# A change to a kernel

A Trainium2 kernel in raw Bass. Each change is traced through the code before it is run; then its result is given, and at the end why.

## The inputs

The reference program's inputs, by name, type and shape:

~~~text
L0_attn_a_x: float32 [4, 512, 256]
L0_attn_a_Wq: float32 [256, 1280]
L0_attn_a_Wdkv: float32 [256, 64]
L0_attn_a_Wkr: float32 [256, 64]
L0_attn_a_Wukv: float32 [64, 512]
L0_attn_a_Wo: float32 [256, 256]
L0_attn_b_residual: float32 [2, 256, 256]
L0_attn_b_W_in: float32 [256, 1344]
L0_attn_b_conv_w: float32 [768, 4]
L0_attn_b_conv_b: float32 [768]
L0_attn_b_A_log: float32 [64]
L0_attn_b_D: float32 [64]
L0_attn_b_dt_bias: float32 [64]
L0_attn_b_norm_w: float32 [512]
L0_attn_b_W_out: float32 [512, 256]
L0_attn_b_mup_vector: float32 [1344]
L0_ffn_W1: float32 [8, 256, 512]
L0_ffn_b1: float32 [8, 512]
L0_ffn_W2: float32 [8, 512, 512]
L0_ffn_b2: float32 [8, 512]
L0_ffn_W3: float32 [8, 512, 256]
L0_ffn_b3: float32 [8, 256]
L0_ffn_Wg: float32 [256, 8]
L0_ffn_bg: float32 [8]
~~~

## The kernel

This version passes the check below. Parts that the changes do not touch are left out, as marked.

~~~python
import itertools
from contextlib import ExitStack
import numpy as np
import concourse.bass as bass
from concourse import mybir
F32 = mybir.dt.float32
F16 = mybir.dt.float16
BF16 = mybir.dt.bfloat16
I32 = mybir.dt.int32
ALU = mybir.AluOpType
ACT = mybir.ActivationFunctionType
AX = mybir.AxisListType
ds = bass.ds
P = 128
B, S, D = 4, 512, 256
NT = B * S // P
# ... lines 17 to 34 left out
class Tensors:
    def __init__(self, nc, ctx, stage):
        self.nc, self.ctx, self.stage, self.sems = nc, ctx, stage, []
    def sb(self, name, shape, dt=F32):
        return self.ctx.enter_context(self.nc.sbuf_tensor(f"{self.stage}_{name}", shape, dt))
    def banks(self, n=8):
        return [self.ctx.enter_context(self.nc.psum_tensor(f"{self.stage}_bank{i}", [P, 512], F32)) for i in range(n)]
    def slab(self, name, size):
        self.sb(name + "_fit", [P, (-self.nc.sbuf_base) % 32 // 4 + 8])
        at = self.nc.sbuf_base + (-self.nc.sbuf_base) % 32
# ... lines 45 to 48 left out
    def sem(self, name):
        self.sems.append(self.ctx.enter_context(self.nc.semaphore(f"{self.stage}_{name}")))
        return self.sems[-1]
# ... lines 52 to 64 left out
def wait_alone(eng, sem, value, passed):
    eng.wait_ge(sem, value)
    eng.sem_inc(passed, 1)
class Chain:
    def __init__(self, eng, sem, passed=None):
        self.eng, self.sem, self.passed, self.base, self.n = eng, sem, passed, 0, 0
    def __call__(self, ins):
# ... lines 72 to 75 left out
        else:
            wait_alone(self.eng, self.sem, self.base + self.n, self.passed)
# ... lines 78 to 106 left out
def layer_norm_stage(nc, stage, X, XTh, XTl, identf, make_alongside):
    G = NT // TB
    with ExitStack() as ctx:
# ... lines 110 to 123 left out
        def _(dve):
            link = Chain(dve, ordered)
            def statistics(g):
# ... lines 127 to 132 left out
                dve.tensor_scalar(mv[:, tiles_of(g), 1], mv[:, tiles_of(g), 1], EPS, None, ALU.add).then_inc(var_ready, 1)
# ... lines 134 to 190 left out
        def _(pe):
            for g in range(G):
# ... lines 193 to 196 left out
                for k in range(KD):
                    for i in range(TB):
                        ins = pe.transpose(bank[g % 2 * KD + k][:, i * P:(i + 1) * P], ring[:, g % 2, i, k * P:(k + 1) * P],
                                           identf[:, :])
# ... lines 201 to 207 left out
def constants_stage(nc, x, cos, sin, X, identf, identb, upper_neg, cosT, sinT):
    with ExitStack() as ctx:
# ... lines 210 to 219 left out
        def _(pool):
            pool.memset(identf[:, :], 0.0).then_inc(cleared, 1)
            pool.memset(upper_neg[:, :], 0.0).then_inc(cleared, 1)
            pool.wait_ge(cleared, 2)
            pool.affine_select(out=identf[:, :], in_=identf[:, :], compare_op=ALU.not_equal, fill=1.0, base=0,
# ... lines 225 to 228 left out
            pool.tensor_copy(identb[:, :], identf[:, :]).then_inc(made, 1)
            pool.wait_ge(made, 3)
def attention_stage(nc, X, XTh, XTl, weights, identf, identb, upper_neg, cosT, sinT, ffn_w, split_w, nope, xn_rows):
# ... lines 232 to 235 left out
    with ExitStack() as ctx:
# ... lines 237 to 255 left out
        sem = t.sem
# ... lines 257 to 264 left out
        passed, zeros_made, rows_cleared, ones_made = sem("passed"), sem("zeros_made"), sem("rows_cleared"), sem("ones_made")
# ... lines 266 to 282 left out
        nth = {job: n for n, job in enumerate(done)}
        nth_second = {job: n for n, job in enumerate(j for j in done if j[0] != "lat")}
        turn = {job: n for n, job in enumerate(j for j in done if j[0] in ("pair", "kr"))}
# ... lines 286 to 293 left out
        def _(sp):
# ... lines 295 to 304 left out
            def put_nope(job):
# ... lines 306 to 309 left out
                for x, part in enumerate((qnh, qnl) if what == "qn" else (knh, knl)):
                    sp.dma_start(nope[what == "kn", x, :, :].rearrange("(t p) n -> p t n", p=P), part[:, :, :]).then_inc(nope_out[what], 16)
            def get_nope(job, half):
# ... lines 313 to 317 left out
                for r, x in enumerate((0, 0, 1) if what == "qn" else (0, 1, 0)):
# ... lines 319 to 322 left out
            def get_keys(b, half):
                heads = slice(half * NH // 2, (half + 1) * NH // 2)
                sp.wait_ge(rope_low, turn["kr", b] + 1)
                sp.dma_start(KB[0:DR, heads, :], krl[:, :].unsqueeze(1).broadcast_to([DR, NH // 2, S])).then_inc(nope_in[half], 16)
            def assemble(pr):
# ... lines 328 to 331 left out
                for x in range(2):
                    rows = slice(x * DR, (x + 1) * DR)
                    sp.dma_start(Q[0:DR, 2 * p + x, :, :], pair[rows, pr % 2, 0, :].unsqueeze(1).broadcast_to([DR, 2, S])
# ... lines 335 to 375 left out
        def _(pe):
# ... lines 377 to 387 left out
            def turn_output(b, k):
                for i in range(TB):
                    ins = pe.transpose(bank[k][:, i * P:(i + 1) * P], O[:, b % 2, i, k * P:(k + 1) * P], identf[:, :])
# ... lines 391 to 471 left out
            def transpose_probs(g, c):
# ... lines 473 to 477 left out
                for j in range(n // P):
                    ins = pe.transpose(bk[:, j * P:(j + 1) * P], prob[:, g % 2, at + j * P:at + (j + 1) * P], identf[:, :])
# ... lines 480 to 594 left out
        def _(dve):
# ... lines 596 to 610 left out
            def outputs(g):
                at = g % 2 * 2 * P
                return bank[7][:, at:at + TB * 2 * (DH + 1)].rearrange("p (i x d) -> p i x d", x=2, d=DH + 1)
            def invert_sums(g):
                dve.wait_ge(out_ready, g + 1)
                dve.reciprocal(rinv[:, :].unsqueeze(2), outputs(g)[:, :, 0, DH:DH + 1]).then_inc(inverted, 1)
                dve.tensor_copy(both[:, :, :], outputs(g)[:, :, 1, 0:DH]).then_inc(inverted, 1)
                dve.wait_ge(inverted, 3 * g + 2)
                dve.tensor_tensor(both[:, :, :], outputs(g)[:, :, 0, 0:DH], both[:, :, :], ALU.add).then_inc(inverted, 1)
            def normalise(g):
                b, h = divmod(g, NH)
                dve.wait_ge(inverted, 3 * g + 3)
                dve.tensor_tensor(O[:, b % 2, :, h * DH:(h + 1) * DH], both[:, :, :],
                                  rinv[:, :].unsqueeze(2).broadcast_to([P, TB, DH]), ALU.mult).then_inc(out_copied, 1)
            def drain(job, x):
# ... lines 626 to 642 left out
                elif what == "op":
                    xt = X[:, n * TB + 2 * x:n * TB + 2 * x + 2, :].rearrange("p i d -> p (i d)")
                    ins = dve.tensor_tensor(xt, bank[x][:, :], xt, ALU.add)
# ... lines 646 to 694 left out
        def _(pool):
            def sum_rope(job):
# ... lines 697 to 700 left out
                wait_alone(pool, first_drained, nth[job] + 1, passed)
                wait_alone(pool, second_drained, nth_second[job] + 1, passed)
                if r >= 2:
                    wait_alone(pool, rope_high, r - 1, passed)
                pool.tensor_tensor(rope[:, r % 2, :], turned[:, r % 2, 0, :], turned[:, r % 2, 1, :], ALU.add).then_inc(summed, 1)
            def low_rope(job):
# ... lines 707 to 710 left out
                wait_alone(pool, rope_high, r + 1, passed)
                if what == "kr":
                    if n:
                        for half in range(2):
                            wait_alone(pool, nope_in[half], HALF_IN * n, passed)
# ... lines 716 to 719 left out
            def high_piece(n):
                wait_alone(pool, piece_in[n % 2], 16 * (n // 2 + 1), passed)
                if n >= 2:
                    wait_alone(pool, piece_out[n % 2], 16 * (n // 2), passed)
                pool.tensor_copy(halves[:, n % 2, 0, :], piece[:, n % 2, :]).then_inc(piece_high, 1)
            def low_piece(n):
                wait_alone(pool, piece_high, n + 1, passed)
# ... lines 727 to 739 left out
def ffn_stage(nc, stage, ins, X, split_w, xn_rows, y_rows, row_moves, c, out):
    G, C = NT // TB, UNITS
    PAIR = TOPK * NT
    identf = c["identf"]
    with ExitStack() as ctx:
        t = Tensors(nc, ctx, stage)
        sb, sem = t.sb, t.sem
# ... lines 747 to 759 left out
        XTh, XTl = (t.at(n, [P, 2, KD, S], F16, second + i * 2 * KD * S * 2) for i, n in enumerate(("XTh", "XTl")))
# ... lines 761 to 768 left out
        tile_start, before, ones = sb("tile_start", [P, NTILE]), sb("before", [P, P], BF16), sb("ones", [P, P], BF16)
# ... lines 770 to 783 left out
        gate, total = sb("gate", [P, TOPK, NT]), sb("total", [P, NT])
# ... lines 785 to 823 left out
        def _(sp):
            sp.dma_start(wg[:, :, :], ins["L0_ffn_Wg"].rearrange("(k p) n -> p k n", p=P)).then_inc(loaded, 16)
            sp.dma_start(bg[:, :], ins["L0_ffn_bg"].unsqueeze(0).broadcast_to([P, NE])).then_inc(loaded, 16)
# ... lines 827 to 833 left out
            sp.dma_start(b3b[:, :, :], ins["L0_ffn_b3"].unsqueeze(0).broadcast_to([P, NE, D])).then_inc(biases, 16)
# ... lines 835 to 853 left out
        def _(pool):
# ... lines 855 to 900 left out
            for at, g in enumerate(BY_POOL):
                pool.wait_ge(weighed, at + 1)
                x = X[:, g * TB:(g + 1) * TB, :]
                pool.tensor_tensor(x, x, back[:, G + g, :, :], ALU.add).then_inc(summed, 1)
        @block.tensor
        def _(pe):
            def turn(g):
# ... lines 908 to 911 left out
                for k in range(KD):
                    for i in range(TB):
                        ins_ = pe.transpose(bank[g % 2 * KD + k][:, i * P:(i + 1) * P], XN[:, g * TB + i, k * P:(k + 1) * P],
                                            identf[:, :])
# ... lines 916 to 942 left out
            def transpose_in(j, par):
                pe.wait_ge(xs_loaded[par], 16 * units_of(j, par))
                for k in range(KD):
                    for a in range(units(j)):
                        at = k * width(j) + a * P
                        ins_ = pe.transpose(bank[0][:, at:at + P], xs[:, par, a, k * P:(k + 1) * P], identf[:, :])
# ... lines 949 to 1001 left out
        def _(act):
# ... lines 1003 to 1056 left out
            for g in BY_POOL:
                act.wait_ge(back_loaded[G + g], 16)
                for n in range(TB):
                    ins_ = act.activation(back[:, G + g, n, :], back[:, G + g, n, :], ACT.Copy,
                                          scale=gate[:, 1, g * TB + n:g * TB + n + 1])
# ... lines 1062 to 1069 left out
        def _(dve):
            link = Chain(dve, ordered)
            def statistics(g):
# ... lines 1073 to 1079 left out
                dve.tensor_scalar(mv[:, tiles_of, 1], mv[:, tiles_of, 1], EPS, None, ALU.add).then_inc(var_ready, 1)
# ... lines 1081 to 1110 left out
            wide = lambda a: a.unsqueeze(2).broadcast_to(grid)
            both_k = lambda a: a.unsqueeze(1).broadcast_to(two)
            dve.wait_ge(loaded, 32)
            dve.wait_ge(logits_ready, G)
            link(dve.tensor_tensor(logit[:, :, :], bank[4][:, 0:NT * NE].rearrange("p (n e) -> p n e", e=NE),
                                   bg[:, :].unsqueeze(1).broadcast_to(grid), ALU.add))
# ... lines 1117 to 1123 left out
            link(dve.scalar_tensor_tensor(rest[:, :, :], mask[:, 0, :, :], -1e30, logit[:, :, :], ALU.mult, ALU.add))
# ... lines 1125 to 1129 left out
            dve.tensor_tensor(both[:, :, :], mask[:, 0, :, :], mask[:, 1, :, :], ALU.add).then_inc(both_ready, 1)
# ... lines 1131 to 1134 left out
            link(dve.tensor_tensor_scan(flat(running), flat(keep), flat(counts), 0.0, ALU.mult, ALU.add))
            link(dve.tensor_scalar(filled_i[:, :], running[:, :, NT - 1], float(P - 1), None, ALU.add))
# ... lines 1137 to 1141 left out
            link(dve.tensor_tensor_scan(both_sizes(ends), both_sizes(apart), both_sizes(sizes), 0.0, ALU.mult, ALU.add))
            dve.tensor_tensor(running[:, :, :], running[:, :, :], counts[:, :, :], ALU.subtract)
            link(dve.scalar_tensor_tensor(ends[:, 1, :], ends[:, 0, NE - 1:NE].broadcast_to([P, NE]), float(WIDE * ST), ends[:, 1, :],
                                          ALU.max, ALU.add))
            link(dve.tensor_tensor(begin[:, :, :], ends[:, :, :], sizes[:, :, :], ALU.subtract))
            dve.tensor_tensor(jump[:, :], begin[:, 1, :], ends[:, 0, :], ALU.subtract)
            link(dve.tensor_tensor(running[:, :, :], running[:, :, :], begin[:, 0, :].unsqueeze(2).broadcast_to([P, NE, NT]), ALU.add))
            dve.wait_ge(ranks_ready, 2)
            link(dve.tensor_tensor(where[:, :, :], bank[5][:, 0:NT * NE].rearrange("p (n e) -> p n e", e=NE),
                                   running[:, :, :].rearrange("p e n -> p n e"), ALU.add))
            per_expert = lambda a: a.unsqueeze(1).broadcast_to(grid)
            link(dve.tensor_tensor(same[:, :, :], where[:, :, :], per_expert(ends[:, 0, :]), ALU.is_ge))
            link(dve.tensor_tensor(same[:, :, :], same[:, :, :], per_expert(jump[:, :]), ALU.mult))
            link(dve.tensor_tensor(where[:, :, :], where[:, :, :], same[:, :, :], ALU.add))
            link(dve.tensor_tensor(picked[:, :, :, :], mask[:, :, :, :], both_k(where[:, :, :]), ALU.mult))
            link(dve.tensor_reduce(slot_f[:, :].rearrange("p (k n) -> p k n", k=TOPK), picked[:, :, :, :], AX.X, ALU.add))
# ... lines 1158 to 1161 left out
            dve.tensor_tensor(at_col[:, :, :], cols16[:, :].unsqueeze(1).broadcast_to([P, PAIR, C]),
                              col_f[:, :].unsqueeze(2).broadcast_to([P, PAIR, C]), ALU.is_equal)
            link(dve.scalar_tensor_tensor(row_f[:, :], col_f[:, :], -float(P), slot_f[:, :], ALU.mult, ALU.add))
# ... lines 1165 to 1168 left out
            link(dve.tensor_tensor(past[:, :, :], tile_start[:, :].unsqueeze(2).broadcast_to(tiles_e),
                                   both_sizes(ends).unsqueeze(1).broadcast_to(tiles_e), ALU.is_ge))
            dve.wait_ge(index_ready, 1)
            dve.tensor_copy(from_rows[:, :], bank[7][:, 0:C]).then_inc(from_ready, 1)
            link(dve.tensor_reduce(tile_e[:, :], past[:, :, :], AX.X, ALU.add))
# ... lines 1174 to 1177 left out
            link(dve.tensor_tensor(place_f[:, :], second_f[:, :], bank[7][:, 0:C], ALU.add))
            link(dve.scalar_tensor_tensor(second_f[:, :], place_f[:, :], 0.0, spare_f[:, :], ALU.is_equal, ALU.mult))
            dve.tensor_tensor(to_rows[:, :], second_f[:, :], place_f[:, :], ALU.add).then_inc(to_ready, 1)
            dve.wait_ge(exp_ready, 1)
            dve.tensor_tensor(picked[:, :, :, :], mask[:, :, :, :], both_k(prob[:, :, :]), ALU.mult)
            link(dve.tensor_reduce(total[:, :], prob[:, :, :], AX.X, ALU.add))
            dve.reciprocal(total[:, :], total[:, :])
            link(dve.tensor_reduce(gate[:, :, :], picked[:, :, :, :], AX.X, ALU.add))
            link(dve.tensor_tensor(gate[:, :, :], gate[:, :, :], total[:, :].unsqueeze(1).broadcast_to([P, TOPK, NT]), ALU.mult))
# ... lines 1187 to 1201 left out
            def finish(j, par):
# ... lines 1203 to 1206 left out
                dve.tensor_tensor(y[:, par, 0:a, :], bank[5][:, 0:a * D].rearrange("p (a d) -> p a d", a=a),
                                  b3b[:, ds(e, 1), :].broadcast_to([P, a, D]), ALU.add).then_inc(y_ready, 1)
# ... lines 1209 to 1222 left out
            for at, (k, g) in enumerate(order):
# ... lines 1224 to 1228 left out
                for n in range(TB):
                    dve.scalar_tensor_tensor(X[:, g * TB + n, :], back[:, k * G + g, n, :], gate[:, k, g * TB + n:g * TB + n + 1],
                                             X[:, g * TB + n, :], ALU.mult, ALU.add).then_inc(added, 1)
SH, SP_, SS, SK = 64, 8, 128, 4
CH = 64
SD = SH * SP_
CONV = SD + 2 * SS
CB = CONV // P
PROJ = SD + CONV + SH
XB = SD // P
# ... lines 1239 to 1241 left out
class SsmWeights:
# ... lines 1243 to 1250 left out
    def sync(self, sp):
        ins, loaded = self.ins, self.loaded
        col = lambda name: ins["L0_attn_b_" + name].unsqueeze(1)
        sp.dma_start(self.w, ins["ssm_W_in"].rearrange("(k p) n -> p k n", p=P)).then_inc(self.w_loaded, 16)
        sp.dma_start(self.mup, ins["ssm_mup_vector"].unsqueeze(0).broadcast_to([P, PROJ])).then_inc(self.w_loaded, 16)
        for half in range(2):
            rows = slice(half * SH, (half + 1) * SH)
# ... lines 1258 to 1284 left out
def ssm_project_stage(nc, XTh, XTl, weights, outs, identf, b_rows):
    wih, wil, conv_w, conv_b, dt_bias, neg_a = weights[:-1]
    zs, skip, dtx, G, CT, FT, Etok, dec, piece = outs
    d_col = weights[-1]
    PAIRS = B // 2
    NC = PAIRS * S // CH
    ORDER = [XB, XB + 1] + list(range(XB))
    with ExitStack() as ctx:
        t = Tensors(nc, ctx, "proj")
        sb, sem = t.sb, t.sem
        taps = sb("taps", [P, 3, S])
        xc = sb("xc", [P, XB, S])
        bc = sb("bc", [P, S])
        wdh, wdl = sb("wdh", [P, KD, 3 * SH], F16), sb("wdl", [P, KD, 3 * SH], F16)
        hi16, lo16 = sb("hi16", [P, PAIRS, S], F16), sb("lo16", [P, PAIRS, S], F16)
        dtt = sb("dtt", [P, B, TB, SH])
# ... lines 1301 to 1304 left out
        three = lambda a, at: (a[:, last + at:last + at + 3, :].rearrange("p a n -> p (a n)").rearrange("p (c n) -> p c n", c=NC))
        u, e, dA, dT = two(zs, 0), two(zs, 2), two(zs, 2), two(skip, 0)
        suffix, ends, Ftok = [three(dtx, 0), three(skip, 1)], two(dtx, 0), starts[:, :]
        bank = t.banks()
        names = ("cleared wd_ready dt_psum dt_read dt_exp dt_u dt_done da_done ft_done suffix_done steps hi_done lo_done "
                 "conv_psum copied tapped silu z_psum z_done xt_psum xt_done b_psum b_done g_psum g_done "
                 "turn_psum turned pieces b_stored ordered pool_ordered passed").split()
# ... lines 1312 to 1314 left out
        half = lambda x: slice(x * CH, (x + 1) * CH)
        channels = identf[:, :].rearrange("p (g x n) -> p x g n", g=4, x=2)
        heads = identf[:, :].rearrange("p (b x h) -> p x b h", b=2, x=2)
        @block.tensor
        def _(pe):
# ... lines 1320 to 1323 left out
            for r in range(PAIRS):
                for bb in range(2):
                    b = 2 * r + bb
                    w = slice((1 - bb) * SH, (3 - bb) * SH)
# ... lines 1328 to 1339 left out
            def gate(b, c):
                pe.wait_ge(s["z_done"], b * XB + c + 1)
                for k in range(KD):
                    w = slice(c * P, (c + 1) * P)
                    ins = product3(pe, bank[3 + c % 2][:, :], (wih[:, k, w], wil[:, k, w]), (XTh[:, k, tok(b)], XTl[:, k, tok(b)]),
                                   k == 0, k == KD - 1)
                ins.then_inc(s["z_psum"], 1)
            def turn_b(b):
                pe.wait_ge(s["silu"], b * CB + 1)
                pe.wait_ge(s["g_done"], b + 1)
                for i in range(TB):
                    ins = pe.transpose(bank[7][:, i * P:(i + 1) * P], bc[:, i * P:(i + 1) * P], identf[:, :])
                ins.then_inc(s["b_psum"], 1)
            def multiply_g(b):
                pe.wait_ge(s["silu"], b * CB + 2)
                pe.wait_ge(s["b_done"], b + 1)
                for i in range(TB):
                    for par in range(2):
                        at = slice((2 * i + par) * CH, (2 * i + par + 1) * CH)
                        for x in range(2):
                            ins = pe.matmul(bank[7][half(x), at], bc[:, at], CT[:, b * TB + i, par * CH:(par + 1) * CH], start=True, stop=True)
                ins.then_inc(s["g_psum"], 1)
            def turn_x(b, late):
# ... lines 1363 to 1367 left out
                for i in (2 * late, 2 * late + 1):
                    pe.wait_ge(s["xt_done"], b * TB + i + 1)
                    for par in range(2):
                        for c in range(XB):
                            at = (par * XB + c) * CH
                            for x in range(2):
                                ins = pe.matmul(bank[5 + i % 2][half(x), at:at + CH], xc[:, c, i * P + par * CH:i * P + (par + 1) * CH],
                                                channels[:, x, :, :], start=True, stop=True)
                    ins.then_inc(s["xt_psum"], 1)
            def turn_by_heads(rows, before, chunks_read):
                pe.wait_ge(s["xt_done"], 2 + chunks_read)
                pe.wait_ge(s["turned"], before)
                for r in range(PAIRS):
                    for c in range(2 * TB):
                        for x in range(2):
                            ins = pe.matmul(bank[5 + r][half(x), c * CH:(c + 1) * CH], rows[:, r * S + c * CH:r * S + (c + 1) * CH],
                                            heads[:, x, :, :], start=True, stop=True)
                    ins.then_inc(s["turn_psum"], 1)
            def turn_carried():
                pe.wait_ge(s["turned"], PAIRS)
                for r in range(PAIRS):
                    for i in range(TB):
                        ins = pe.transpose(bank[5 + r][:, i * P:(i + 1) * P], FT[:, r, i * P:(i + 1) * P], identf[:, :])
                    ins.then_inc(s["turn_psum"], 1)
            def spread_ends(par):
                pe.wait_ge(s["turned"], (3 + par) * PAIRS)
                end = par * CH + CH - 1
                for r in range(PAIRS):
                    pe.matmul(bank[5 + r][:, :], identf[:, end:end + 1].broadcast_to([P, P]), Ftok[:, r * S:(r + 1) * S],
# ... lines 1397 to 1400 left out
            for b in range(B):
                for c in range(XB):
                    conv_block(b, c + 2)
                    gate(b, c)
# ... lines 1405 to 1429 left out
        def _(act):
# ... lines 1431 to 1459 left out
            def skipped(b, c):
# ... lines 1461 to 1465 left out
                act.activation(skip[:, b * XB + c, :], xc[:, c, :], ACT.Copy, scale=d_col[:, c:c + 1])
            def gate(b, i):
                act.wait_ge(s["z_psum"], b * TB + i + 1)
                if b == B - 1 and i == 0:
                    act.wait_ge(s["dt_done"], 1)
                if b == B - 1 and i == 2:
                    act.wait_ge(s["lo_done"], 1)
                    act.wait_ge(s["suffix_done"], 1)
                act.activation(zs[:, b * TB + i, :], bank[3 + i % 2][:, :], ACT.Silu).then_inc(s["z_done"], 1)
# ... lines 1475 to 1491 left out
            for N in range(NB):
# ... lines 1493 to 1502 left out
                if n < XB:
                    gate(b, n)
                if n == 0 and b:
                    skipped(b - 1, XB - 1)
# ... lines 1507 to 1533 left out
            skipped(B - 1, XB - 1)
# ... lines 1535 to 1538 left out
        def _(dve):
# ... lines 1540 to 1544 left out
            dve.tensor_copy(wdh[:, :, SH:2 * SH], wih[:, :, PROJ - SH:PROJ])
            dve.tensor_copy(wdl[:, :, SH:2 * SH], wil[:, :, PROJ - SH:PROJ]).then_inc(s["wd_ready"], 1)
            link(dve.memset(starts[:, :], 0.0))
            def sum_taps(b, n):
                dve.wait_ge(s["copied"], b * CB + n + 1)
                c, x, acc = ORDER[n], bank[n % 3], taps[:, n % 3, :]
                for back in range(1, SK):
                    w = conv_w[:, c, SK - 1 - back:SK - back]
                    ins = dve.scalar_tensor_tensor(acc[:, back:S], x[:, 0:S - back], w, acc[:, back:S], ALU.mult, ALU.add)
# ... lines 1554 to 1557 left out
            def softplus():
# ... lines 1559 to 1561 left out
                for term in LOG_SERIES[-2::-1]:
                    steps(dve.scalar_tensor_tensor(dT, dT, term, e, ALU.add, ALU.mult))
                    yield
                dve.wait_ge(s["dt_u"], 1)
                dve.tensor_tensor(dT, dT, u, ALU.add).then_inc(s["dt_done"], 1)
                yield
            def decays():
                first_steps = lambda a: a.rearrange("p (i n) -> p i n", n=CH)[:, :, 0:1]
# ... lines 1570 to 1574 left out
                dve.tensor_tensor_scan(FT[:, :, :].rearrange("p r n -> p (r n)"), dA, starts[:, :], 0.0, ALU.mult, ALU.add).then_inc(s["ft_done"], 1)
# ... lines 1576 to 1587 left out
        def _(pool):
            link = Chain(pool, s["pool_ordered"], s["passed"])
            pool.memset(suffix[0][:, :, CH - 1:], 1.0)
            wait_alone(pool, s["da_done"], 1, s["passed"])
            wait_alone(pool, s["turn_psum"], PAIRS, s["passed"])
            pool.memset(suffix[1][:, :, CH - 1:], 1.0)
            link(pool.tensor_copy(suffix[0][:, :, 0:CH - 1], dA.rearrange("p (c n) -> p c n", n=CH)[:, :, 1:CH]))
            for k in range(6):
                a, out = suffix[k % 2], suffix[1 - k % 2] if k < 5 else ends.rearrange("p (c n) -> p c n", n=CH)
                ins = pool.tensor_tensor(out[:, :, 0:CH], a[:, :, 0:CH], a[:, :, (1 << k):(1 << k) + CH], ALU.mult)
# ... lines 1598 to 1602 left out
            wait_alone(pool, s["turned"], PAIRS, s["passed"])
            def weigh(n):
                wait_alone(pool, s["xt_done"], n + 3, s["passed"])
                dt = dtt[:, :, :, :].rearrange("p b i h -> p (b i) h")[:, n, :]
                x = per_head(dtx[:, n, :])
                pool.tensor_tensor(x, x, dt.unsqueeze(2).broadcast_to([P, SH, SP_]), ALU.mult)
# ... lines 1609 to 1611 left out
        def _(sp):
# ... lines 1613 to 1615 left out
            def spread_halves(part, src):
                for r in range(PAIRS):
                    for bb in range(2):
                        sp.dma_start(piece[part * SH:(part + 1) * SH, 2 * r + bb, :], src[bb * SH:(bb + 1) * SH, r, :]).then_inc(s["pieces"], 16)
# ... lines 1620 to 1628 left out
def ssm_heads_stage(nc, ins, X, inputs, weights, identf, b_rows):
    zs, skip, dtx, G, CT, FT, Etok, dec, piece = inputs
    wo, ident8, picks, select, eps, windows = weights
    RING, WINDOWS, YB = 6, windows.shape[1], 3
    PAIRS_B, PAIRS_Q = SH // 2, SH // 2 // XB
    NP = B * PAIRS_B
    GROUP = 4 * SP_
    NC = 2 * TB
    with ExitStack() as ctx:
        t = Tensors(nc, ctx, "ssm")
        sb, sem = t.sb, t.sem
        L = sb("L", [P, RING - B // 2, S])
        slots = [L[:, n, :] for n in range(RING - B // 2)] + [FT[:, r, :] for r in range(B // 2)]
# ... lines 1642 to 1648 stand in the diff
        Y = ctx.enter_context(nc.psum_tensor("ssm_Y", [P, YB, NC, CH], F32))
        U = ctx.enter_context(nc.psum_tensor("ssm_U", [P, 2, S], F32))
        bank = t.banks(3)
# ... lines 1652 to 1660 stand in the diff
        loaded, hot_made, picks_made, more_picks = sem("loaded"), sem("hot_made"), sem("picks_made"), sem("more_picks")
        ident_made, cleared, eps_made, select_made = sem("ident_made"), sem("cleared"), sem("eps_made"), sem("select_made")
# ... lines 1663 to 1669 stand in the diff
        grown = U[:, :, 0:SD // 2].rearrange("p x (k n) -> p k x n", n=2 * SP_)
        by_halves = lambda a: a.rearrange("p (k x n) -> p k x n", x=2, n=2 * SP_)
        def place(m):
# ... lines 1673 to 1683 stand in the diff
        @block.sync
        def _(sp):
            def load_b(b):
                if b >= 2:
                    sp.wait_ge(upd_psum, (b - 1) * (NC - 1))
                for x in range(2):
                    sp.dma_start(Bt[half(x), b % 2, :, :], b_rows[b].rearrange("(c t) n -> t c n", t=CH)).then_inc(bt_loaded[b % 2], 16)
            load_b(0)
            sp.dma_start(wo[:, :, :], ins["ssm_W_out"].rearrange("(k p) n -> p k n", p=P)).then_inc(loaded, 16)
            sp.dma_start(norm_w[:, :], ins["ssm_norm_w"].rearrange("(c p) -> p c", p=P),
# ... lines 1694 to 1697 left out
        def _(pe):
            used = {"update": 0, "inter": 0, "decay": 0, "squares": 0, "output": 0}
            def third_free():
                pe.wait_ge(decay_kept, used["decay"])
                pe.wait_ge(ss_read, used["squares"])
                pe.wait_ge(added, used["output"])
            def fourth_free():
                pe.wait_ge(state_done, used["update"])
                pe.wait_ge(inter_read, used["inter"])
                pe.wait_ge(added, used["output"])
            def spread(p):
                b, m = divmod(p, PAIRS_B)
                if p >= 2:
                    pe.wait_ge(scan_done, p - 1)
                if p in (0, 4):
                    pe.wait_ge(picks_made, p // 4 + 1)
                if p == SH // 4:
                    pe.wait_ge(more_picks, 1)
                q, group, h = place(m)
                pe.matmul(bank[p % 2][:, :], picks[:, q * PAIRS_Q + group * 2 + h, :], piece[:, b, :], start=True, stop=True).then_inc(bc_ready, 1)
            def multiply(p):
# ... lines 1719 to 1726 stand in the diff
                    for n in range(2):
# ... lines 1728 to 1734 stand in the diff
                if c == 0:
                    pe.wait_ge(bt_loaded[b % 2], (b // 2 + 1) * 32)
                pe.wait_ge(edtx_done, b * TB + i + 1)
                fourth_free()
                for x in range(2):
                    ins = pe.matmul(U[:, x, 0:SD // 2], Bt[half(x), b % 2, c, :], edtx[half(x), (b * TB + i) % 2, par, :], start=True, stop=True)
                ins.then_inc(upd_psum, 1)
                used["update"] += 1
            def carry(b, q):
# ... lines 1744 to 1747 left out
                pe.matmul(bank[2][:, :], select[:, b % 2 * XB + q, :], FTh[:, b // 2, :], start=True, stop=False)
                pe.matmul(bank[2][:, :], select[:, b % 2 * XB + q, :], FTl[:, b // 2, :], start=False, stop=True).then_inc(decay_psum, 1)
                pe.wait_ge(state_done, (NC - 1) * (b + 1))
                fourth_free()
                for c in range(NC - 1):
                    i, par = divmod(c + 1, 2)
                    ins = pe.matmul(U[:, 1, c * CH:(c + 1) * CH], states[:, c, q * P:(q + 1) * P],
                                    CT[:, b * TB + i, par * CH:(par + 1) * CH], start=True, stop=True)
# ... lines 1756 to 1761 stand in the diff
                third_free()
                for i in range(TB):
                    ins = pe.matmul(bank[2][:, i:i + 1], square[:, b * XB + q, i * P:(i + 1) * P], ones[:, :], start=True, stop=True)
                ins.then_inc(ss_psum, 1)
                used["squares"] += 1
            def project(b, i):
                pe.wait_ge(wo_scaled, 1)
                pe.wait_ge(gated, b * XB + XB)
                if i % 2 == 0:
                    third_free() if i == 0 else fourth_free()
                for c in range(XB):
                    ins = pe.matmul((bank[2] if i < 2 else U[:, 1, :])[:, i % 2 * D:(i % 2 + 1) * D], skip[:, b * XB + c, i * P:(i + 1) * P],
                                    wo[:, c, :], start=c == 0, stop=c == XB - 1)
                ins.then_inc(out_psum, 1)
            spread(0)
            spread(1)
# ... lines 1778 to 1791 stand in the diff
                if p - TB in outputs:
                    used["output"] += 2
        @block.scalar
        def _(act):
            def window(p):
                b, m = divmod(p, PAIRS_B)
                if p >= WINDOWS:
                    act.wait_ge(y_done, (p - WINDOWS) // 2 + 1)
                q, group, h = place(m)
                at = (q * PAIRS_Q + group * 2 + h) * SP_
                chunks = dtx[:, b * TB:(b + 1) * TB, :].rearrange("p i (a d) -> p (i a) d", a=2)
                for x in range(2):
                    ins = act.activation(windows[half(x), p % WINDOWS, :, (2 * x + h) * SP_:(2 * x + h + 1) * SP_],
                                         chunks[half(x), :, at:at + SP_], ACT.Copy)
                ins.then_inc(window_done, 1)
            def keep_decay(b, q):
# ... lines 1808 to 1814 stand in the diff
                act.wait_ge(gated, n + 1)
                act.activation(square[:, n, :], skip[:, n, :], ACT.Square).then_inc(sq_done, 1)
            def root(b):
                act.wait_ge(eps_made, 1)
                act.wait_ge(ss_read, (b + 1) * XB)
                if b:
                    act.wait_ge(rstd_done, b)
                act.activation(sd[:, :], ssum[:, :], ACT.Sqrt, scale=1.0 / SD, bias=eps[:, :]).then_inc(sd_done, 1)
# ... lines 1823 to 1825 left out
            act.wait_ge(hot_made, 1)
            act.activation(pick(SH // 4, SH // 2), hot(SH // 4, SH // 2), ACT.Copy, scale=UNSCALE).then_inc(more_picks, 1)
            act.activation(FTh[:, :, :], FT[:, :, :], ACT.Copy, scale=1.0 / UNSCALE).then_inc(ft_high, 1)
            for p in range(LAST):
                if WINDOWS <= p < NP:
                    window(p)
                if p == 2:
                    for bb in range(2):
                        for x in range(2):
                            at = bb * SH + x * SH // 2
                            ins = act.activation(
                                select[:, bb * XB:(bb + 1) * XB, :].rearrange("p q (g x h r) -> p x (q g) h r", x=2, h=2, r=SP_)[:, x, :, :, :],
                                identf[:, at:at + SH // 2].rearrange("p (k h) -> p k h", h=2).unsqueeze(3).broadcast_to([P, 16, 2, SP_]),
                                ACT.Copy, scale=UNSCALE)
# ... lines 1840 to 1852 stand in the diff
                rows = slice(par * CH, (par + 1) * CH)
                dve.tensor_copy(ident8[rows, :].rearrange("p (c n) -> p c n", n=CH),
                                identf[rows, rows].unsqueeze(1).broadcast_to([CH, 2 * TB, CH])).then_inc(ident_made, 1)
            dve.tensor_scalar(pick(4, SH // 4), hot(4, SH // 4), UNSCALE, None, ALU.mult).then_inc(picks_made, 1)
            dve.memset(ones[:, :], 1.0).then_inc(ones_done, 1)
            dve.memset(ssum[:, :], 0.0).then_inc(sum_cleared, 1)
            dve.wait_ge(ident_made, 2)
# ... lines 1860 to 1862 left out
            def scale_out_weights():
                dve.wait_ge(loaded, 32)
                for c in range(XB):
                    last = dve.tensor_scalar(wo[:, c, :], wo[:, c, :], norm_w[:, c:c + 1], None, ALU.mult)
                last.then_inc(wo_scaled, 1)
            def scan(p):
                dve.wait_ge(bc_ready, p + 1)
                if p >= RING:
                    dve.wait_ge(y_done, (p - RING) // 2 + 1)
                dve.tensor_tensor_scan(slots[p % RING], bank[p % 2][:, :], ident8[:, :], 0.0, ALU.mult,
                                       ALU.add).then_inc(scan_done, 1)
            def fade(b, c):
                v = b * (NC - 1) + c
# ... lines 1876 to 1878 left out
            def take_update(b, c):
                v = b * (NC - 1) + c
                dve.wait_ge(upd_psum, v + 1)
                if c == 0:
                    if b:
                        dve.wait_ge(inter_psum, b * XB)
                    dve.tensor_copy(by_halves(states[:, 0, :]), grown).then_inc(state_done, 1)
                else:
                    dve.wait_ge(faded, b * (NC - 2) + c)
                    dve.tensor_tensor(by_halves(states[:, c, :]), by_halves(states[:, c, :]), grown, ALU.add).then_inc(state_done, 1)
            def read_inter(b, q):
                n = b * XB + q
# ... lines 1891 to 1901 stand in the diff
                dve.wait_ge(sum_cleared, b + 1)
                if q:
                    dve.wait_ge(ss_read, n)
                dve.tensor_tensor(ssum[:, :], ssum[:, :], bank[2][:, 0:TB], ALU.add).then_inc(ss_read, 1)
            def invert_root(b):
                dve.wait_ge(sd_done, b + 1)
                if b:
# ... lines 1909 to 1911 left out
            def add_output(b, half):
                dve.wait_ge(rstd_done, b + 1)
                dve.wait_ge(out_psum, TB * b + 2 * half + 2)
                for i in range(2):
                    at = 2 * half + i
                    x = X[:, b * TB + at, :]
                    ins = dve.scalar_tensor_tensor(x, (bank[2] if half == 0 else U[:, 1, :])[:, i * D:(i + 1) * D], rstd[:, at:at + 1], x, ALU.mult, ALU.add)
                ins.then_inc(added, 1)
            for p in range(LAST):
                if p < NP:
                    scan(p)
                if p == 3:
                    split_decays()
                if p == 5:
                    scale_out_weights()
                if p - 1 in updates:
                    take_update(*updates[p - 1])
                if p in updates and updates[p][1]:
                    fade(*updates[p])
# ... lines 1931 to 1945 stand in the diff
                b = p // PAIRS_B
                wait_alone(pool, scan_done, p + 1, passed)
                pool.tensor_tensor(slots[p % RING], slots[p % RING], G[:, b, :], ALU.mult).then_inc(mult_done, 1)
            def weigh(b, i):
                n = b * TB + i
                if n >= 2:
# ... lines 1952 to 1965 stand in the diff
            weigh(0, 1)
            for p in range(LAST):
                if p < NP:
                    mult(p)
                if p + 2 in updates and updates[p + 2][1] % 2 == 0:
# ... lines 1971 to 1980 stand in the diff
        inputs = (t.sb("zs", [P, B * XB, S]), t.sb("skip", [P, B * XB, S]), t.sb("dtx", [P, NT, SD]),
                  t.sb("G", [P, B, S]), t.sb("CT", [P, NT, P]),
                  t.sb("FT", [P, B // 2, S]), t.sb("Etok", [P, B, TB, SH]), t.sb("dec", [P, B, 2 * TB - 1, SH]),
                  t.sb("piece", [2 * SH, B, S], F16))
        with ExitStack() as inner:
            t = Tensors(nc, inner, "ssmi")
            XTh, XTl = t.sb("XTh", [P, KD, B * S], F16), t.sb("XTl", [P, KD, B * S], F16)
            weights = (t.sb("wih", [P, KD, PROJ], F16), t.sb("wil", [P, KD, PROJ], F16), t.sb("conv_w", [P, CB, SK]),
                       t.sb("conv_b", [P, CB]), t.sb("dt_bias", [P, 1]), t.sb("neg_a", [P, 1]), t.sb("d_col", [P, XB]))
            scratch = inputs[0][:, 0:NT // 2, :].rearrange("p a n -> p (a n)")
            layer_norm_stage(nc, "ln2", X, XTh, XTl, c["identf"], lambda t: SsmWeights(t, ins, scratch, *weights))
            ssm_project_stage(nc, XTh, XTl, weights, inputs, c["identf"], b_rows)
        t = Tensors(nc, ctx, "ssmh")
        weights = (t.sb("wo", [P, XB, D]), t.sb("ident8", [P, S]), t.sb("picks", [P, SH // 2, P], F16),
                   t.sb("select", [P, 2 * XB, P], F16), t.sb("eps", [P, 1]), t.sb("windows", [P, 4, 2 * TB, 4 * SP_]))
        ssm_heads_stage(nc, ins, X, inputs, weights, c["identf"], b_rows)
def attention_layer(nc, ins, X, c, ffn_w, split_w, nope, xn_rows):
    with ExitStack() as ctx:
# ... lines 1999 to 2001 left out
        constants_stage(nc, ins["x"], ins["cos"], ins["sin"], X, c["identf"], identb, upper_neg, cosT, sinT)
# ... lines 2003 to 2010 left out
        layer_norm_stage(nc, "ln0", X, XTh, XTl, c["identf"], lambda t: SplitWeights(t, parts))
        attention_stage(nc, X, XTh, XTl, (wr, wt, wx, wu, wo), c["identf"], identb, upper_neg, cosT, sinT, ffn_w,
                        split_w, nope, xn_rows)
def build(nc, ins, out):
    with ExitStack() as ctx:
        t = Tensors(nc, ctx, "main")
        X = t.sb("X", [P, NT, D])
        c = {"identf": t.sb("identf", [P, P])}
# ... lines 2019 to 2024 left out
        nope = nc.dram_tensor("nope", [2, 2, NH * DH, S], F16, kind="Internal").ap()
# ... lines 2026 to 2035 left out
def attention_weights(Wq, Wdkv, Wkr, Wukv):
# ... lines 2037 to 2041 left out
    mixed = np.concatenate([nope, Wdkv, Wkr, Wkr, swap(Wkr), swap(Wkr)], axis=1)
    up = Wukv.reshape(LAT, NH, 2, DH).transpose(0, 2, 1, 3).reshape(LAT, 2 * NH * DH)
    return {"att_turned": turned, "att_mixed": mixed, "att_up": up}
def ssm_weights(W_in, conv_w, conv_b, D, norm_w, W_out, mup_vector):
    W_in, conv_w, conv_b, D, norm_w, W_out, mup_vector = (np.asarray(w) for w in (W_in, conv_w, conv_b, D, norm_w, W_out, mup_vector))
# ... lines 2047 to 2049 left out
    return {"ssm_W_in": W_in[:, proj], "ssm_mup_vector": mup_vector[proj], "ssm_conv_w": conv_w[conv], "ssm_conv_b": conv_b[conv],
            "ssm_d": np.repeat(D, SP_)[rows], "ssm_norm_w": norm_w[rows], "ssm_W_out": W_out[rows]}
# ... lines 2052 to 2055 left out
def kernel(**inputs):
# ... lines 2057 to 2061 left out
    arrays |= ssm_weights(*(inputs[f"L0_attn_b_{n}"] for n in ("W_in", "conv_w", "conv_b", "D", "norm_w", "W_out", "mup_vector")))
# ... lines 2063 to 2073 left out
~~~

## The check

Each version is built for the chip and then run in the instruction-level simulator with its race detector on. The run must end, and the outputs must be finite and agree with the reference within bounds. A version can fail by a data race, a semaphore race, a deadlock, NaN or inf, wrong values, a read of memory that it has not written, or a refusal by the build. The simulator fills memory that was never written with NaN and refuses most reads of bytes that still belong to an earlier tile.

## Change 1, to the kernel above

~~~diff
--- before.py
+++ after.py
@@ -1642,7 +1642,7 @@
         Bt = sb("Bt", [P, 2, NC, P])
         edtx, states = sb("edtx", [P, 2, 2, SD // 2]), sb("states", [P, NC - 1, SD])
         carried = sb("carried", [P, S - CH])
-        norm_w, one_hot = sb("norm_w", [P, XB]), sb("one_hot", [P, SH])
+        norm_w, one_hot = sb("norm_w", [P, XB]), carried[:, 0:SH]
         FTh, FTl = sb("FTh", [P, B // 2, S], F16), sb("FTl", [P, B // 2, S], F16)
         square, ones = zs, sb("ones", [P, 1])
         ssum, sd, rstd = sb("ssum", [P, TB]), sb("sd", [P, TB]), sb("rstd", [P, TB])
@@ -1652,9 +1652,10 @@
         bc_ready, scan_done, mult_done, window_done, y_done = (sem(n) for n in ("bc_ready", "scan_done", "mult_done",
                                                                                 "window_done", "y_done"))
         edtx_done, upd_psum, faded, state_done = (sem(n) for n in ("edtx_done", "upd_psum", "faded", "state_done"))
-        decay_psum, decay_kept, inter_psum, inter_read, mixed = (sem(n) for n in ("decay_psum", "decay_kept", "inter_psum",
-                                                                                  "inter_read", "mixed"))
-        y_read, gated, sq_done, ss_psum, ss_read = (sem(n) for n in ("y_read", "gated", "sq_done", "ss_psum", "ss_read"))
+        decay_psum, decay_kept, inter_psum, inter_read, skip_added = (sem(n) for n in ("decay_psum", "decay_kept", "inter_psum",
+                                                                                  "inter_read", "skip_added"))
+        carried_added = sem("carried_added")
+        gated, sq_done, ss_psum, ss_read = (sem(n) for n in ("gated", "sq_done", "ss_psum", "ss_read"))
         sd_done, rstd_done, out_psum, added = (sem(n) for n in ("sd_done", "rstd_done", "out_psum", "added"))
         ones_done, sum_cleared, passed = sem("ones_done"), sem("sum_cleared"), sem("passed")
         bt_loaded = [sem(f"bt_loaded{i}") for i in range(2)]
@@ -1663,7 +1664,7 @@
         ft_high, ft_low, wo_scaled = sem("ft_high"), sem("ft_low"), sem("wo_scaled")
         block = t.block()
         pick = lambda h0, h1: picks[:, h0:h1, :].rearrange("p h (a n) -> p h a n", a=2)
-        hot = lambda h0, h1: (one_hot[:, :].rearrange("p (a h) -> p h a", a=2)[:, h0:h1, :].unsqueeze(3)
+        hot = lambda h0, h1: (one_hot.rearrange("p (a h) -> p h a", a=2)[:, h0:h1, :].unsqueeze(3)
                               .broadcast_to([P, h1 - h0, 2, CH]))
         per_head = lambda a: a.rearrange("p (h q) -> p h q", q=SP_)
         wide = lambda a: a.unsqueeze(2).broadcast_to([P, SH, SP_])
@@ -1673,11 +1674,13 @@
             q, at = divmod(m, PAIRS_Q)
             return q, at // 4 * 2 + at % 2, at // 2 % 2
         updates = {c: (0, c) for c in range(NC - 1)}
-        inters = {8 + 2 * q: (0, q) for q in range(XB)}
+        inters = {at: (0, q) for q, at in enumerate((8, 11, 14, 16))}
         for b in range(1, B):
-            updates |= {PAIRS_B * (b - 1) + 17 + 2 * c: (b, c) for c in range(NC - 1)}
-            inters |= {PAIRS_B * b + 2 * q - 1: (b, q) for q in range(XB)}
-        finishes = {PAIRS_B * b + at: (b, q) for b in range(B) for q, at in enumerate((12, 20, 28, 36) if b + 1 < B else (12, 20, 28, 35))}
+            updates |= {PAIRS_B * (b - 1) + 16 + 2 * c: (b, c) for c in range(NC - 1)}
+            inters |= {PAIRS_B * b + at: (b, q) for q, at in enumerate((-2, 2, 6, 10))}
+        finishes = {PAIRS_B * b + at: (b, q) for b in range(B)
+                    for q, at in enumerate((13 if b == 0 else 11, 19, 27, 35 if b + 1 < B else 34))}
+        opens = {0: 0, 1: 1, 4: 2, 14: 3} | {PAIRS_Q * (n - 2) + 4: n for n in range(XB, B * XB)}
         outputs = {PAIRS_B * b + (42 if b + 1 < B else 41): b for b in range(B)}
         LAST = NP + 16
         half = lambda x: slice(x * CH, (x + 1) * CH)
@@ -1719,8 +1722,6 @@
                 b, m = divmod(p, PAIRS_B)
                 q, _, h = place(m)
                 at = b * XB + q
-                if m % PAIRS_Q == 0 and at >= YB:
-                    pe.wait_ge(y_read, at - YB + 1)
                 pe.wait_ge(window_done, p + 2)
                 pe.wait_ge(mult_done, p + 2)
                 for c in range(NC):
@@ -1728,7 +1729,7 @@
                         group = place(m + n)[1]
                         ins = pe.matmul(Y[group * GROUP:(group + 1) * GROUP, at % YB, c, :],
                                         windows[:, (p + n) % WINDOWS, c, :],
-                                        slots[(p + n) % RING][:, c * CH:(c + 1) * CH], start=h == 0 and c == 0, stop=h == 1 and c == NC - 1)
+                                        slots[(p + n) % RING][:, c * CH:(c + 1) * CH], start=False, stop=at > 0 and m % PAIRS_Q == PAIRS_Q - 2 and c == NC - 1)
                 ins.then_inc(y_done, 1)
             def update(b, c):
                 i, par = divmod(c, 2)
@@ -1756,6 +1757,16 @@
                 ins.then_inc(inter_psum, 1)
                 used["decay"] += 1
                 used["inter"] += 1
+            def open_block(n):
+                if n >= YB:
+                    pe.wait_ge(gated, n - YB + 1)
+                pe.matmul(Y[:, n % YB, :, :].rearrange("p c n -> p (c n)"), identf[:, :], skip[:, n, :], start=True,
+                          stop=False).then_inc(skip_added, 1)
+            def add_carried(b, q):
+                n = b * XB + q
+                pe.wait_ge(inter_read, n + 1)
+                pe.matmul(Y[:, n % YB, 1:, :].rearrange("p c n -> p (c n)"), identf[:, :], carried[:, :], start=False,
+                          stop=n == 0).then_inc(carried_added, 1)
             def sum_squares(b, q):
                 pe.wait_ge(ones_done, 1)
                 pe.wait_ge(sq_done, b * XB + q + 1)
@@ -1778,14 +1789,18 @@
             for p in range(LAST):
                 if p + 2 < NP:
                     spread(p + 2)
-                if 4 <= p <= NP + 2 and p % 2 == 0:
-                    multiply(p - 4)
+                if p in opens:
+                    open_block(opens[p])
+                if 3 <= p <= NP + 1 and p % 2:
+                    multiply(p - 3)
                 if p in updates:
                     update(*updates[p])
                 if p in inters:
                     carry(*inters[p])
-                if p - 3 in finishes:
-                    sum_squares(*finishes[p - 3])
+                if p - 3 in inters:
+                    add_carried(*inters[p - 3])
+                if p - 4 in finishes:
+                    sum_squares(*finishes[p - 4])
                 for i in range(TB):
                     if p - 1 - i in outputs:
                         project(outputs[p - 1 - i], i)
@@ -1808,7 +1823,7 @@
                 n = b * XB + q
                 act.wait_ge(decay_psum, n + 1)
                 if n:
-                    act.wait_ge(mixed, n)
+                    act.wait_ge(carried_added, n)
                 act.activation(carried[:, :], bank[2][:, CH:], ACT.Copy).then_inc(decay_kept, 1)
             def square_up(b, q):
                 n = b * XB + q
@@ -1840,13 +1855,13 @@
                     ins.then_inc(select_made, 1)
                 if p in inters:
                     keep_decay(*inters[p])
-                if p - 2 in finishes:
-                    square_up(*finishes[p - 2])
+                if p - 1 in finishes:
+                    square_up(*finishes[p - 1])
                 if p in outputs:
                     root(outputs[p])
         @block.vector
         def _(dve):
-            dve.tensor_tensor(one_hot[:, :], identf[:, 0:SH], identf[:, SH:], ALU.add).then_inc(hot_made, 1)
+            dve.tensor_tensor(one_hot, identf[:, 0:SH], identf[:, SH:], ALU.add).then_inc(hot_made, 1)
             dve.wait_ge(hot_made, 1)
             dve.tensor_scalar(pick(0, 4), hot(0, 4), UNSCALE, None, ALU.mult).then_inc(picks_made, 1)
             for par in range(2):
@@ -1891,11 +1906,11 @@
                 dve.wait_ge(inter_psum, n + 1)
                 dve.wait_ge(decay_kept, n + 1)
                 dve.tensor_tensor(carried[:, :], U[:, 1, 0:S - CH], carried[:, :], ALU.mult).then_inc(inter_read, 1)
-            def read_block(b, q):
+            def gate_block(b, q):
                 n = b * XB + q
                 dve.wait_ge(y_done, (b * PAIRS_B + (q + 1) * PAIRS_Q) // 2)
-                dve.wait_ge(mixed, n + 1)
-                dve.tensor_tensor(skip[:, n, :], Y[:, n % YB, :, :].rearrange("p c n -> p (c n)"), skip[:, n, :], ALU.add).then_inc(y_read, 1)
+                dve.wait_ge(carried_added, n + 1)
+                dve.tensor_tensor(skip[:, n, :], Y[:, n % YB, :, :].rearrange("p c n -> p (c n)"), zs[:, n, :], ALU.mult).then_inc(gated, 1)
             def read_squares(b, q):
                 n = b * XB + q
                 dve.wait_ge(ss_psum, n + 1)
@@ -1931,15 +1946,15 @@
                 if p - 2 in inters:
                     read_inter(*inters[p - 2])
                 if p in finishes:
-                    read_block(*finishes[p])
-                if p - 5 in finishes:
-                    read_squares(*finishes[p - 5])
+                    gate_block(*finishes[p])
+                if p - 6 in finishes:
+                    read_squares(*finishes[p - 6])
                 if p - 1 in outputs:
                     invert_root(outputs[p - 1])
-                if p - 4 in outputs:
-                    add_output(outputs[p - 4], 0)
-                if p - 6 in outputs:
-                    add_output(outputs[p - 6], 1)
+                if p - 3 in outputs:
+                    add_output(outputs[p - 3], 0)
+                if p - 5 in outputs:
+                    add_output(outputs[p - 5], 1)
         @block.gpsimd
         def _(pool):
             def mult(p):
@@ -1952,14 +1967,6 @@
                     wait_alone(pool, upd_psum, min((n - 2) // TB * (NC - 1) + 2 * ((n - 2) % TB) + 2, ((n - 2) // TB + 1) * (NC - 1)), passed)
                 pool.tensor_tensor(per_head(edtx[:, n % 2, :, :].rearrange("p a d -> p (a d)")), per_head(dtx[:, n, :]), wide(Etok[:, b, i, :]),
                                    ALU.mult).then_inc(edtx_done, 1)
-            def mix(b, q):
-                n = b * XB + q
-                wait_alone(pool, inter_read, n + 1, passed)
-                pool.tensor_tensor(skip[:, n, CH:], skip[:, n, CH:], carried[:, :], ALU.add).then_inc(mixed, 1)
-            def gate(b, q):
-                n = b * XB + q
-                wait_alone(pool, y_read, n + 1, passed)
-                pool.tensor_tensor(skip[:, n, :], skip[:, n, :], zs[:, n, :], ALU.mult).then_inc(gated, 1)
             pool.memset(windows[:, :, :, :], 0.0).then_inc(cleared, 1)
             pool.memset(eps[:, :], EPS).then_inc(eps_made, 1)
             weigh(0, 0)
@@ -1971,10 +1978,6 @@
                     b, c = updates[p + 2]
                     if (b, c) != (0, 0) and (b, c) != (0, 2):
                         weigh(b, c // 2)
-                if p - 3 in inters:
-                    mix(*inters[p - 3])
-                if p - 1 in finishes:
-                    gate(*finishes[p - 1])
 def ssm_layer(nc, ins, X, c, b_rows):
     with ExitStack() as ctx:
         t = Tensors(nc, ctx, "ssml")
~~~

### Trace

1. Hunks, in order.
 - `one_hot` becomes `carried[:, 0:SH]`, a view instead of its own tensor.
 - `mixed` and `y_read` go; `skip_added` and `carried_added` come.
 - `hot` drops its `[:, :]`.
 - `inters` for b = 0 moves from 8, 10, 12, 14 to 8, 11, 14, 16. Updates for b ≥ 1 move from 17 + 2c to 16 + 2c. `finishes` moves and `opens` is new.
 - `multiply` loses its `y_read` wait and uses `start=False`, with a new `stop`.
 - New on TensorE: `open_block` (identity × skip into a Y bank, start) and `add_carried` (identity × carried into columns 64 to 511 of Y).
 - The TensorE loop: multiply one trip earlier on odd p, opens, add_carried at inters + 3, sum_squares at finishes + 4.
 - ScalarE: `keep_decay` waits on `carried_added`; `square_up` runs one trip after a finish.
 - VectorE: `gate_block` multiplies Y by zs into skip; later offsets shift.
 - GpSimd loses `mix` and `gate`.

2. Constants. SH = 64, so PAIRS_B = 32. XB = 512 / 128 = 4 and PAIRS_Q = 8. TB = 4, so NC = 8 and NC - 1 = 7. NP = 128, LAST = 144, YB = 3. `identity × skip` covers 512 fp32 columns, exactly one bank. `Y[:, n % YB, 1:, :]` is 448 columns, the width of `carried`.

3. Can `keep_decay(0, 0)` overwrite `one_hot` while it is still read? VectorE reads it for `pick(0, 4)` and `pick(4, SH // 4)`. TensorE waits for both through `picks_made` in `spread(4)`, at p = 2. The write to `carried` waits on `decay_psum`, raised by TensorE at p = 8. The printed ScalarE read stands before its loop on the same queue, and TensorE's `multiply(4)` at p = 7 waits `window_done` ≥ 6, which a later activation of that queue raises in the loop. No harm is visible here.

4. Is each Y bank opened before anything adds to it, and only after its last reader?
 - Block 0 opens at p = 0, multiplies run at p = 3 to 9, and carried is added at 11. Block 1 opens at 1, with multiplies from 11.
 - Block 3 reuses bank 0 at p = 14 and waits `gated` ≥ 1, raised by VectorE at 13.
 - Block 7 opens at 44 and waits `gated` ≥ 5; finish (1, 0) is at 43, and its carried is added at 45.
 - Block 15 opens at 108, waits `gated` ≥ 13 (finish at 107), and its carried is added at 109.
 
 The PSUM page says a `first_mm` matmul clears the bits of the whole bank on the quadrants it writes and sets those of its columns. With the full-width open first, later start=False matmuls add to skip. That part holds together.

5. Do the stop flags matter? For `at > 0` only the last pair's c = 7 matmuls carry stop, into groups 2 and 3. The PSUM page says `last_mm` has no observable effect on hardware. Whether the simulator complains is not shown, so nothing rests on it.

6. Are the removed waits replaced? `gate_block` waits `carried_added` ≥ n + 1 and `y_done`. Both come after `open_block(n)` on TensorE, so the skip read precedes the overwrite. `square` is zs; ScalarE writes it after `gated`, which VectorE raises on reading zs. The `y_read` wait became the `gated` wait in `open_block`. These close.

7. Carry chain, first trips.
 - p = 8: `carry(0, 0)`; VectorE's `read_inter(0, 0)` at its p = 10.
 - p = 11: `carry(0, 1)` needs `decay_kept` ≥ 1 and `inter_read` ≥ 1; then `add_carried(0, 0)` gives `carried_added` = 1, which lets `keep_decay(0, 1)` go.
 - p = 14: `carry(0, 2)` needs `decay_kept` ≥ 2 and `inter_read` ≥ 2, both available; then `add_carried(0, 1)`.
 
 After p = 14, `inter_psum` reaches 3.

8. p = 16 needs care because two tables now meet there. `updates |= {PAIRS_B * (b - 1) + 16 + 2 * c: (b, c) ...}` gives updates[16] = (1, 0). `enumerate((8, 11, 14, 16))` gives inters[16] = (0, 3). TensorE's body says `if p in updates: update(...)` before `if p in inters: carry(...)`, so `update(1, 0)` is issued before `carry(0, 3)`. Does anything make that order circular?
 - `update(1, 0)`: its `fourth_free()` waits `state_done` ≥ 7 and `inter_read` ≥ 3, both attainable. It raises `upd_psum` to 8 and sets `used["update"]` to 8.
 - `carry(0, 3)`: the two decay matmuls, then `pe.wait_ge(state_done, (NC - 1) * (b + 1))` = 7, which is met. Then `fourth_free()`, whose first line is `pe.wait_ge(state_done, used["update"])` = 8.
 - The eighth `state_done` comes from `take_update(1, 0)` on VectorE at its p = 17. It takes the c == 0 branch: `if b: dve.wait_ge(inter_psum, b * XB)`, that is `inter_psum` ≥ 4.
 - `inter_psum` rises once per carry, by `ins.then_inc(inter_psum, 1)` after the inter matmuls. Its fourth increment is that of `carry(0, 3)`, which stands behind the `fourth_free` just described.

 TensorE needs state_done = 8 from VectorE; VectorE needs inter_psum = 4 from TensorE. Neither can advance.

9. Could another increment break the cycle? `state_done` is raised only in `take_update`, in order; seven come from b = 0. `inter_psum` stands only in `carry`, on the printed lines. Lines 1744 to 1747 at the head of `carry` are left out, but they precede the decay matmuls and cannot remove the later `fourth_free`. Before the change, `carry(0, 3)` ran at p = 14 and `update(1, 0)` at p = 17, so the wait could be met.

10. Do later batches have the same meeting? Updates for b = 2 start at 48, and the inters of b = 1 are 30, 34, 38, 42. For b = 3 they start at 80, after 62 to 74. Only the first batch collides.

11. Weighing. The aliasing of `one_hot`, the Y openings and the gating trace clean. The wait cycle at p = 16 depends on fixed queue order and counts, so it occurs on every schedule, before any output of this stage. The forecast is a hang with TensorE in `carry(0, 3)` and VectorE in `take_update(1, 0)`.

Verdict before the run: it deadlocks (chance of passing: 3 in 100).

### Result

The version deadlocked.

~~~text
DeadlockException: Deadlock detected!
simulate(): machine quiescent with 18 timeline(s) still parked — deadlock:
  core 0 I-16607: parked on SemWait { wait: SyncWait { sync_type: semaphore, id: 160, ant_name: Some("ssm_upd_psum"), wait_mode: sem_ge_imm, wait_value: Some(14), wait_reg: None }, receive_overhead_ns: 0 }
  core 0 I-16893: parked on SemWait { wait: SyncWait { sync_type: semaphore, id: 158, ant_name: Some("ssm_state_done"), wait_mode: sem_ge_imm, wait_value: Some(8), wait_reg: None }, receive_overhead_ns: 12 }
  core 0 I-18844: parked on SemWait { wait: SyncWait { sync_type: semaphore, id: 152, ant_name: Some("ssm_carried_added"), wait_mode: sem_ge_imm, wait_value: Some(3), wait_reg: None }, receive_overhead_ns: 8 }
[cut]
~~~

## Why change 1 failed

Another version passed the same check. Against the failing version:

~~~diff
--- before.py
+++ after.py
@@ -1674,7 +1674,7 @@
             q, at = divmod(m, PAIRS_Q)
             return q, at // 4 * 2 + at % 2, at // 2 % 2
         updates = {c: (0, c) for c in range(NC - 1)}
-        inters = {at: (0, q) for q, at in enumerate((8, 11, 14, 16))}
+        inters = {at: (0, q) for q, at in enumerate((7, 10, 13, 15))}
         for b in range(1, B):
             updates |= {PAIRS_B * (b - 1) + 16 + 2 * c: (b, c) for c in range(NC - 1)}
             inters |= {PAIRS_B * b + at: (b, q) for q, at in enumerate((-2, 2, 6, 10))}
@@ -1729,7 +1729,7 @@
                         group = place(m + n)[1]
                         ins = pe.matmul(Y[group * GROUP:(group + 1) * GROUP, at % YB, c, :],
                                         windows[:, (p + n) % WINDOWS, c, :],
-                                        slots[(p + n) % RING][:, c * CH:(c + 1) * CH], start=False, stop=at > 0 and m % PAIRS_Q == PAIRS_Q - 2 and c == NC - 1)
+                                        slots[(p + n) % RING][:, c * CH:(c + 1) * CH], start=False, stop=at > 0 and h == 1 and c == NC - 1)
                 ins.then_inc(y_done, 1)
             def update(b, c):
                 i, par = divmod(c, 2)
@@ -1791,14 +1791,14 @@
                     spread(p + 2)
                 if p in opens:
                     open_block(opens[p])
+                if p - 3 in inters:
+                    add_carried(*inters[p - 3])
                 if 3 <= p <= NP + 1 and p % 2:
                     multiply(p - 3)
                 if p in updates:
                     update(*updates[p])
                 if p in inters:
                     carry(*inters[p])
-                if p - 3 in inters:
-                    add_carried(*inters[p - 3])
                 if p - 4 in finishes:
                     sum_squares(*finishes[p - 4])
                 for i in range(TB):
@@ -1939,12 +1939,12 @@
                     split_decays()
                 if p == 5:
                     scale_out_weights()
+                if p - 2 in inters:
+                    read_inter(*inters[p - 2])
                 if p - 1 in updates:
                     take_update(*updates[p - 1])
                 if p in updates and updates[p][1]:
                     fade(*updates[p])
-                if p - 2 in inters:
-                    read_inter(*inters[p - 2])
                 if p in finishes:
                     gate_block(*finishes[p])
                 if p - 6 in finishes:
~~~

At p = 16 both `updates` and `inters` now name work. TensorE issues `update(1, 0)` first, which raises `used["update"]` to 8. Then `carry(0, 3)` reaches `fourth_free()`, which waits for `state_done` ≥ 8: the value 8 of the parked wait I-16893 (likely this one). The eighth increment is in `take_update(1, 0)` on VectorE, which first waits `inter_psum` ≥ 4. Only `carry(0, 3)` gives that fourth increment.

The other parked waits look like followers. `keep_decay(0, 3)` wants `carried_added` ≥ 3, due from TensorE at p = 17. `upd_psum` ≥ 14 is likely `load_b(3)`.

The repair moves the carries to 7, 10, 13, 15, so `carry(0, 3)` precedes `update(1, 0)`. That update then waits `inter_read` ≥ 4, so `read_inter(0, 3)` must precede `take_update(1, 0)` at VectorE's p = 17. It needs `keep_decay(0, 3)`, hence `add_carried(0, 2)` ahead of the update at p = 16. The two moved calls supply both orders, so the cycle is cured.

The rule, from the code: a queue stopped at a wait never issues what stands behind it. A chip would hang too: the Trainium skill's page on debugging hangs names an unsatisfiable set of semaphore waits as a cause (not run).

The trace in hindsight. The forecast was right. Step 8 decided it: `state_done` ≥ 8 against `inter_psum` ≥ 4, and the printed message carries the same 8. Step 9 rightly kept the omitted head of `carry` from weakening the cycle. Step 7's count of `carried_added` agrees with the parked value 3, since `add_carried(0, 2)` stands at p = 17. The result leaves open the stop flags of step 5 and the clean tracing of the Y banks in step 4; a deadlock this early tests neither in full. The trace named no second fault.

To carry over. When a change reschedules a software pipeline with cumulative semaphore counts, list the trips at which two tables now meet, and for each wait find whether its increment depends on work queued behind that wait.
